# A change to a kernel

A Trainium2 kernel in raw Bass. Each change is traced through the code before it is run; then its result is given, and at the end why.

## The inputs

From the reference program:

~~~python
kernel_name = 'mk_flamingo_gated_d4_seqx_r8_c6f1cf'
~~~

The reference program's inputs, by name, type and shape:

~~~text
x: float32 [4, 256, 128]
ctx_1024: float32 [4, 256, 128]
mask_BxSxS2_bk0: bool [4, 256, 256]
g_xattn: float32 [4]
g_ffn: float32 [4]
L0_xattn_Wq: float32 [128, 128]
L0_xattn_Wk: float32 [128, 128]
L0_xattn_Wv: float32 [128, 128]
L0_xattn_Wo: float32 [128, 128]
L0_ffn_W_Q: float32 [128, 128]
L0_ffn_W_K: float32 [128, 128]
L0_ffn_W_O: float32 [128, 128]
L0_ffn_W_inv: float32 [128, 128]
L0_ffn_V_fwd: float32 [8, 128, 64]
L0_ffn_W_fwd: float32 [8, 128, 64]
L0_ffn_U_fwd: float32 [8, 128, 64]
L0_ffn_b_fwd: float32 [8, 128]
L0_ffn_V_inv: float32 [8, 128, 64]
L0_ffn_W_inv_exp: float32 [8, 128, 64]
L0_ffn_U_inv: float32 [8, 128, 64]
L0_ffn_b_inv: float32 [8, 128]
L0_ffn_router_w1: float32 [128, 128]
L0_ffn_router_b1: float32 [128]
L0_ffn_router_w2: float32 [8, 128]
L0_ffn_router_b2: float32 [8]
L0_ffn_alpha_bi: float32 []
L0_ffn_expert_bias: float32 [8]
L1_xattn_Wq: float32 [1024, 128]
L1_xattn_Wkv: float32 [2048, 128]
L1_xattn_Wo: float32 [128, 1024]
L1_xattn_nbias: float32 [1]
L1_ffn_centroids: float32 [8, 128]
L1_ffn_gamma: float32 [8, 128]
L1_ffn_beta: float32 [8, 128]
L1_ffn_W1: float32 [8, 512, 128]
L1_ffn_b1: float32 [8, 512]
L1_ffn_W2: float32 [8, 128, 512]
L1_ffn_b2: float32 [8, 128]
L2_ffn_kernel: float32 [128, 128]
L2_ffn_bias: float32 [128]
L2_ffn_a: float32 [128, 16]
L2_ffn_b: float32 [16, 128]
L3_xattn_ln_l_w: float32 [128]
L3_xattn_ln_l_b: float32 [128]
L3_xattn_ln_c_w: float32 [128]
L3_xattn_ln_c_b: float32 [128]
L3_xattn_Wq: float32 [128, 1024]
L3_xattn_Wkv: float32 [128, 2048]
L3_xattn_Wo: float32 [1024, 128]
L3_xattn_bo: float32 [128]
L3_ffn_gate_w: float32 [8, 128]
L3_ffn_gate_k: float32 [8, 128, 512]
L3_ffn_up_k: float32 [8, 128, 512]
L3_ffn_down_k: float32 [8, 512, 128]
L3_ffn_sh_gate: float32 [128, 256]
L3_ffn_sh_up: float32 [128, 256]
L3_ffn_sh_down: float32 [256, 128]
~~~

## The kernel

This version passes the check below. Parts that the changes do not touch are left out, as marked.

~~~python
from contextlib import ExitStack
import numpy as np
import concourse.bass as bass
from concourse import mybir
F32 = mybir.dt.float32
F32R = mybir.dt.float32r
U8 = mybir.dt.uint8
ALU = mybir.AluOpType
ACT = mybir.ActivationFunctionType
AX = mybir.AxisListType
P = 128
B, S, D = 4, 256, 128
T = B * S
# ... lines 14 to 17 left out
BLK = 32
GH = P // BLK
NG = H // GH
DH8 = D // H
DH = 64
NQ = 4
# ... lines 24 to 76 left out
    def at(self, call, i, k):
        return i * self.per + (call * self.per * self.passes + k + START)
def build(nc, x, ctx_tok, ctx_t, mask, small, wa0, wf0, wb1, wf1, sel, wb3, wf3, spreads, out):
    stack = ExitStack()
    with stack:
# ... lines 82 to 113 left out
        cap = raw_b[:, CAP:CAP + B * 2 * S].rearrange("p (b k q) -> p b k q", b=B, k=2)
# ... lines 115 to 121 left out
        ps = stack.enter_context(nc.psum_tensor("banks", [P, 8, HALF], F32))
        def bank(i, n=1):
            return ps[:, i, :] if n == 1 else ps[:, i:i + n, :].rearrange("p a b -> p (a b)")
        def half(t, h):
            return t[:, h * HALF:(h + 1) * HALF]
# ... lines 127 to 265 left out
        A = signals("a", NG, yp=4, y=4, v=2, mx=16, red=16, m2=2, mt=2, yf=2, s=8, p=8, pv=4,
                    raw=2, rt=2, att=2)
        s_acl = sem("a_tile_cleared")
        s_ainit = sem("a_cleared")
        s_aw, s_aq, s_ah, s_al, s_sel, s_ch = [sem("a_" + n) for n in (
            "weights_split", "projected", "projected_high", "projected_low", "selectors_copied", "context_high_copied")]
        a_y, a_yf, a_ky = wr[:, 0:1024], wr[:, 1024:2048], wr[:, 2048:4096]
        a_kh, a_kl = wr[:, 4096:5120], wr[:, 5120:6144]
        a_sel = wr[:, 6144:8192]
        a_w = (wr[:, 8192:8448], wr[:, 8448:8704])
        a_vall = wf[:, 0:1024]
        a_vg = wf[:, 1024:2048].rearrange("p (t j c) -> p t j c", t=NT, j=GH)
        a_p = [wf[:, 2048 + 1024 * k:3072 + 1024 * k] for k in range(2)]
        a_p += [raw_a[:, 6144 + 1024 * k:7168 + 1024 * k] for k in range(2)]
        a_m2 = wf[:, 4096:5120].rearrange("p (t j c) -> p t j c", t=NT, j=GH)
        a_raw = wf[:, 5120:6144]
        a_nm = wf[:, 6144:6176].rearrange("p (t j) -> p t j", t=NT)
        a_rec = wf[:, 6176:6208].rearrange("p (t j) -> p t j", t=NT)
        a_att = wf[:, 7168:8192].rearrange("p (t d) -> p t d", t=NT)
        a_att_t = wf[:, 1024:2048]
        STEPS = 2 * NG
        UNITS = (1, 0, 3, 2)
        def a_rows(j):
            return slice(BLK * j, BLK * (j + 1))
        def a_bank(x, k):
            return 2 * x + k if x < 2 else 4 + k
        def a_back(x):
            return 5 if x else 6
        def a_selector(k, g, low):
            at = ((k * NG + g) * 2 + low) * P
            return a_sel[:, at:at + P]
        def small_project_pe(pe):
            pe.wait_ge(s_aw, 2)
            for n in range(4):
                h, k = n // 2, n % 2
                if k:
                    pe.wait_ge(s_ctx, h + 1)
                else:
                    pe.wait_ge(s_xs, h + 1)
                src = (half(ch, h), half(cl, h)) if k else (half(xh, h), half(xl, h))
                mm3(bank(2 + n), [w[:, k * P:(k + 1) * P] for w in a_w], src).then_inc(s_aq, 1)
        def small_project_act(act):
            for n in range(4):
                act.wait_ge(s_aq, n + 1)
                nc.scalar.activation(half((xh, a_kh)[n % 2], n // 2), bank(2 + n), ACT.Copy).then_inc(s_ah, 1)
        def small_project_dve(dve):
            for n in range(4):
                dve.wait_ge(s_ah, n + 1)
                hi, lo = ((xh, xl), (a_kh, a_kl))[n % 2]
                nc.vector.tensor_tensor(half(lo, n // 2), bank(2 + n), half(hi, n // 2).bitcast(F32), ALU.subtract)\
                    .then_inc(s_al, 1)
        def small_pe(pe, c, m):
            def at(name, k):
                pe.wait_ge(A[name].sem, A[name].at(c, 0, k))
            def stream(n, k=5, at=0):
                for _ in range(n):
                    nc.tensor.matmul(ps[:, k, at:at + P], ident, ident, start=True, stop=True)
            def rows(x, k):
                g, h = x // 2, x % 2
                if x < 2:
                    if c == 0:
                        pe.wait_ge(s_al, 2 * h + k + 1)
                    else:
                        pe.wait_ge(s_xs, 2 * splits(m) + h + 1)
                elif c == 0 and x == 2:
                    pe.wait_ge(s_va, 1)
                hi, lo = (((xh, xl), (a_kh, a_kl)), ((xh, xl), (ch, cl)))[c][k]
                nc.tensor.matmul(bank(a_bank(x, k)), a_selector(k, g, 0), half(hi, h), start=True, stop=False)
                nc.tensor.matmul(bank(a_bank(x, k)), a_selector(k, g, 1), half(lo, h), start=False, stop=True)\
                    .then_inc(A["yp"].sem, 1)
            def maxima(x, n, beside=()):
                pair, j = n // GH, n % GH
                if n == 0:
                    at("y", 2 * x + 2)
                at("red", 8 * x + n - 1)
                for e in range(2):
                    t = 4 * (x % 2) + 2 * pair + e
                    last = nc.tensor.matmul(ps[:, 7 - n % 2, e * S:(e + 1) * S], a_y[a_rows(j), t * P:(t + 1) * P],
                                            half(a_ky, x % 4)[a_rows(j), pair * S:(pair + 1) * S],
                                            start=True, stop=True)
                    if e:
# ... lines 347 to 360 stand in the diff
                at("m2", x + 1)
                if x and x + 1 < STEPS:
                    at("y", 2 * (x + 1) + 2)
                elif x:
                    at("att", x - 1)
                for t in range(4):
                    last = nc.tensor.transpose(ps[:, a_back(x), t * P:(t + 1) * P],
                                               a_m2[:, 4 * (x % 2) + t, :, :].rearrange("p j c -> p (j c)"), ident)
                last.then_inc(A["mt"].sem, 1)
            def scores_ready(x, k):
                at("p", 4 * x + k - 1)
            def scores(x, k, *blocks):
                u = UNITS[k]
                b = u // 2
                for kb in blocks:
                    for j in range(2 * (u % 2), 2 * (u % 2) + 2):
                        last = nc.tensor.matmul(ps[:, j, kb * S:(kb + 1) * S],
                                                half(a_ky, x % 4)[a_rows(j), b * S + kb * P:b * S + (kb + 1) * P],
                                                half(a_yf, x % 2)[a_rows(j), b * S:(b + 1) * S],
                                                start=True, stop=True)
                if 1 in blocks:
                    last.then_inc(A["s"].sem, 1)
            def values(x, b):
                if b == 0:
                    at("v", x + 1)
                    at("raw", x)
                    if x + 2 < STEPS:
                        at("y", 2 * (x + 2) + 1)
                at("p", 4 * x + 2 * b + 2)
                for kb in range(2):
                    for j in range(GH):
                        last = nc.tensor.matmul(ps[a_rows(j), 4, b * S:(b + 1) * S],
                                                a_vg[:, 4 * (x % 2) + 2 * b + kb, j, :],
                                                a_p[2 * b + j // 2][:, (2 * (j % 2) + kb) * S:(2 * (j % 2) + kb + 1) * S],
                                                start=kb == 0, stop=kb == 1)
                last.then_inc(A["pv"].sem, 1)
            def sums_back(x):
                at("raw", x + 1)
                if x + 1 < STEPS:
                    at("yf", x + 2)
                else:
                    at("att", x)
                for t in range(4 * (x % 2), 4 * (x % 2) + 4):
                    last = nc.tensor.transpose(ps[:, 5, (t % 4) * P:(t % 4 + 1) * P],
                                               a_raw[:, t * P:(t + 1) * P], ident)
                last.then_inc(A["rt"].sem, 1)
            def slot(x):
                def more(n, *units):
                    for k in units:
                        scores_ready(x, k)
                    maxima(x + 1, n, [lambda e, k=k: scores(x, k, e) for k in units])
                def next_rows(k):
                    if x + 2 < STEPS:
                        if x and k:
                            at("att", x)
# ... lines 416 to 437 stand in the diff
                x = STEPS - 1
                at("yf", x + 1)
                for k in range(2):
                    scores_ready(x, k)
                    scores(x, k, 0, 1)
                sums_back(x - 1)
                if c == 0:
                    quant_pe(pe, 7)
                for k in range(2, 4):
                    scores_ready(x, k)
                    scores(x, k, 0, 1)
                if c == 0:
                    small_out_transposes(pe, 0)
                values(x, 0)
                if c == 0:
                    small_out_product(pe, 0)
                values(x, 1)
                sums_back(x)
                if c == 0:
                    f0_compose_small_pe(pe)
                    pe.wait_ge(s_qw, 1)
                    small_out_transposes(pe, 1)
                    f0_compose_first_pe(pe, 0)
                    small_out_product(pe, 1)
            def value_product(t):
                last = nc.tensor.matmul(ps[:, 4 + t // 4, (t % 4) * P:(t % 4 + 1) * P], out_t[:, t * P:(t + 1) * P],
                                        col("wv0"), start=True, stop=True)
                if t == NT - 1:
                    last.then_inc(s_vp, 1)
            def fill(n):
                if c == 0 and n < NT:
                    value_product(n)
                stream(2 if c or n >= NT else 1, 0)
            pe.wait_ge(s_sel, 2 * c + 2)
            for k in range(2):
                rows(0, k)
                stream(3, 6)
            for n in range(8):
                maxima(0, n)
                if n < 2:
                    rows(1, n)
                    if c:
                        stream(1, 0)
                else:
                    fill(n - 2)
            for n in range(6, 10):
                fill(n)
            maxima(1, 0)
            maxima_back(0)
            stream(6, 3)
            for x in range(STEPS - 1):
                slot(x)
            last_slot()
        def small_selectors(copy, k):
            return copy(a_sel[:, 1024 * k:1024 * (k + 1)], raw_b[:, RSEL[k]:RSEL[k] + 1024])
        def small_operands_act(act):
            act.wait_ge(ld["ctx_t"], 16)
            nc.scalar.activation(half(ch, 0), half(out_t, 0), ACT.Copy).then_inc(s_ch, 1)
            act.wait_ge(ld["a0"], 16)
            nc.scalar.activation(a_w[0], raw_a[:, RA0:RA0 + 2 * P], ACT.Copy).then_inc(s_aw, 1)
            nc.scalar.activation(half(ch, 1), half(out_t, 1), ACT.Copy).then_inc(s_ch, 1)
        def small_operands_pool(pool):
            pool.wait_ge(s_aw, 1)
            nc.gpsimd.tensor_tensor(a_w[1], raw_a[:, RA0:RA0 + 2 * P], a_w[0].bitcast(F32), ALU.subtract).then_inc(s_aw, 1)
            pool.wait_ge(ld["sel"], 32)
            for k in range(2):
                small_selectors(nc.gpsimd.tensor_copy, k).then_inc(s_sel, 1)
        def small_act(act, c):
            vsrc = a_vall if c == 0 else ctok[:, :, :].rearrange("p t d -> p (t d)")
            vsrc = vsrc.rearrange("p (t d) -> p t d", t=NT)
            def at(name, k):
                act.wait_ge(A[name].sem, A[name].at(c, 0, k))
            def stacked(x, k):
                at("yp", 2 * x + k + 1)
                src = bank(a_bank(x, k))
                if k:
                    if x >= 4:
                        at("s", 4 * (x - 4) + 4)
                    ins = nc.scalar.activation(half(a_ky, x % 4), src, ACT.Identity, bias=col("one_rows"))
                else:
                    if x >= 2:
                        at("yf", x - 1)
                    ins = nc.scalar.activation(half(a_y, x % 2), src, ACT.Copy)
                ins.then_inc(A["y"].sem, 1)
            def value_tiles(x):
                t = slice(4 * (x % 2), 4 * (x % 2) + 4)
                nc.scalar.activation(a_vg[:, t, :, 0:DH8],
                                     vsrc[:, t, (x // 2) * BLK:(x // 2 + 1) * BLK].rearrange("p t (j d) -> p t j d", j=GH),
                                     ACT.Copy).then_inc(A["v"].sem, 1)
            def sums(x):
                at("pv", 2 * x + 2)
                nc.scalar.activation(half(a_raw, x % 2), bank(4), ACT.Copy).then_inc(A["raw"].sem, 1)
            def weights(x, k):
                u = UNITS[k]
                at("s", 4 * x + k + 1)
                nc.scalar.activation(a_p[u], bank(2 * (u % 2), 2), ACT.Exp,
                                     scale=float(1.0 / np.sqrt(np.float32(DH8)))).then_inc(A["p"].sem, 1)
            def slot(x):
                ahead = x + 2 < STEPS
                if x:
# ... lines 538 to 546 stand in the diff
                    value_tiles(x + 1)
            for x in range(2):
                stacked(x, 0)
                stacked(x, 1)
            if c == 0:
                act.wait_ge(s_vp, 1)
                nc.scalar.activation(a_vall, bank(4, 2), ACT.Copy).then_inc(s_va, 1)
                act.wait_ge(s_va, 1)
            else:
                act.wait_ge(ld["ctx_tok"], 16)
            act.wait_ge(s_ainit, c + 1)
            for x in range(2):
                value_tiles(x)
            for x in range(STEPS):
                slot(x)
            if c:
                context_tiles_act(act, 0)
            sums(STEPS - 1)
            if c == 0:
                f0_compose_small_act(act)
                act.wait_ge(s_ot, 2)
                small_out_copy(lambda dst, src: nc.scalar.activation(dst, src, ACT.Copy), 1)
            else:
                context_tiles_act(act, 1)
        def small_pool(pool, c):
            for t in (a_m2, a_vg):
                nc.gpsimd.memset(t, 0.0).then_inc(s_acl, 1)
            pool.wait_ge(s_acl, 2 * (c + 1))
            nc.gpsimd.memset(a_vg[:, :, :, DH8:DH8 + 1], 1.0).then_inc(s_ainit, 1)
        def small_context_dve(dve):
            for h in range(2):
                dve.wait_ge(s_xf, h + 1)
                nc.vector.tensor_tensor(half(xl, h), bank(6 + h), half(xh, h).bitcast(F32), ALU.subtract).then_inc(s_xs, 1)
                dve.wait_ge(s_ch, h + 1)
                nc.vector.tensor_tensor(half(cl, h), half(out_t, h), half(ch, h).bitcast(F32), ALU.subtract).then_inc(s_ctx, 1)
        def small_dve(dve, order, c, queried, asides):
            def at(name, k):
                dve.wait_ge(A[name].sem, A[name].at(c, 0, k))
            def largest(x, n):
                t, j = 4 * (x % 2) + 2 * (n // GH), n % GH
                at("mx", 8 * x + n + 1)
                nc.vector.tensor_reduce(a_nm[:, t:t + 2, j], bank(7 - n % 2).rearrange("p (e k) -> p e k", e=2),
                                        AX.X, ALU.max, negate=True).then_inc(A["red"].sem, 1)
            def minus(x):
                h = x % 2
                at("red", 8 * x + 8)
                nm = a_nm[:, 4 * h:4 * h + 4, :]
                hi = a_m2[:, 4 * h:4 * h + 4, :, 24]
                lo = a_m2[:, 4 * h:4 * h + 4, :, 25]
                order.step(nc.vector.tensor_copy(hi.bitcast(F32R), nm))
                nc.vector.tensor_tensor(lo.bitcast(F32R), nm, hi, ALU.subtract).then_inc(A["m2"].sem, 1)
            def queries(x):
                at("mt", x + 1)
                nc.vector.tensor_tensor(half(a_yf, x % 2), bank(a_back(x)), half(a_y, x % 2).bitcast(F32), ALU.add)\
                    .then_inc(A["yf"].sem, 1)
            def normalise(x):
                at("rt", x + 1)
                h = x % 2
                sums = bank(5).rearrange("p (t j c) -> p t j c", t=4, j=GH)
                rec = a_rec[:, 4 * h:4 * h + 4, :]
                order.step(nc.vector.reciprocal(rec, sums[:, :, :, DH8]))
                nc.vector.tensor_tensor(
                    a_att[:, 4 * h:4 * h + 4, (x // 2) * BLK:(x // 2 + 1) * BLK].rearrange("p t (j d) -> p t j d", j=GH),
                    sums[:, :, :, 0:DH8], rec.unsqueeze(3).to_broadcast((P, 4, GH, DH8)), ALU.mult)\
                    .then_inc(A["att"].sem, 1)
            def slot(x):
                for n in range(2 if x else 1, 8):
                    largest(x + 1, n)
                    if x and n == 3:
                        normalise(x - 1)
# ... lines 617 to 625 stand in the diff
                asides[1]()
                normalise(STEPS - 1)
            for n in range(8):
                largest(0, n)
            dve.wait_ge(s_ainit, c + 1)
            minus(0)
            largest(1, 0)
            queries(0)
            queried()
            for x in range(STEPS - 1):
                slot(x)
            last_slot()
        def small_out_transposes(pe, h):
            pe.wait_ge(A["att"].sem, A["att"].at(0, NG, h - 1))
            for t in range(4 * h, 4 * h + 4):
                last = nc.tensor.transpose(ps[:, 6 + h, (t % 4) * P:(t % 4 + 1) * P], a_att[:, t, :], ident)
            last.then_inc(s_ot, 1)
        def small_out_product(pe, h):
            pe.wait_ge(s_oc, h + 1)
            tokens_half(a_att_t, col("wo0"), h)
        def small_out_copy(copy, h):
            copy(half(a_att_t, h), bank(6 + h)).then_inc(s_oc, 1)
        def context_sums(dve, order):
            dve.wait_ge(ld["ctx_tok"], 16)
            for h in range(2):
                norm_stats(order, 4 * h, Z[1], ctok)
                at = slice(4 * h, 4 * h + 4)
                nc.vector.tensor_scalar(Z[1].ve[:, at], Z[1].mv[:, at, 1], EPS, None, ALU.add).then_inc(s_cv, 1)
        def context_pool(pool):
            for h in range(2):
                at = slice(4 * h, 4 * h + 4)
                pool.wait_ge(s_cv, h + 1)
                nc.gpsimd.tensor_tensor(Z[1].rs[:, at], Z[1].ve[:, at], mhalf[:, :], ALU.pow).then_inc(s_cp, 1)
        def context_factors(dve, order):
            dve.wait_ge(s_cv, 2)
            dve.wait_ge(s_cp, 2)
            rs, ve = Z[1].rs[:, :], Z[1].ve[:, :]
            order.step(nc.vector.tensor_tensor(m2col, rs, rs, ALU.mult))
            order.step(nc.vector.scalar_tensor_tensor(out=m2col, in0=m2col, scalar=-0.5, in1=ve, op0=ALU.mult, op1=ALU.mult))
            order.step(nc.vector.scalar_tensor_tensor(out=rs, in0=m2col, scalar=1.5, in1=rs, op0=ALU.add, op1=ALU.mult))
            nc.vector.scalar_tensor_tensor(out=ve, in0=Z[1].mv[:, :, 0], scalar=-1.0, in1=rs, op0=ALU.mult, op1=ALU.mult)\
                .then_inc(s_cr, 1)
        def context_tiles_act(act, h):
            act.wait_ge(s_cr, 1)
            for t in range(4 * h, 4 * h + 4):
                nc.scalar.activation(ctok[:, t, :], ctok[:, t, :], ACT.Identity, bias=Z[1].ve[:, t:t + 1],
                                     scale=Z[1].rs[:, t:t + 1]).then_inc(s_cn, 1)
        def context_pe(pe):
            for h in range(2):
                for t in range(4 * h, 4 * h + 4):
                    pe.wait_ge(s_cn, t + 1)
                    last = nc.tensor.transpose(ps[:, 6 + h, (t % 4) * P:(t % 4 + 1) * P], ctok[:, t, :], ident)
                last.then_inc(s_xt, 1)
        def context_act(act, m):
            for h in range(2):
                act.wait_ge(s_xt, 2 * m + h + 1)
                w, b = col("ln_c_w"), col("ln_c_b")
                nc.scalar.activation(half(out_t, h), bank(6 + h), ACT.Identity, bias=b, scale=w)
                nc.scalar.activation(half(ch, h), bank(6 + h), ACT.Identity, bias=b, scale=w).then_inc(s_xf, 1)
        def context_low(dve, m, h):
            dve.wait_ge(s_xf, 2 * m + h + 1)
            nc.vector.tensor_tensor(half(cl, h), half(out_t, h), half(ch, h).bitcast(F32), ALU.subtract).then_inc(s_xs, 1)
        class Count:
            def __init__(self, name, total):
                self.sem, self.total = sem("w_" + name), total
            def wait(self, eng, c, n):
                if n > 0:
                    eng.wait_ge(self.sem, c * self.total + n)
        NG8 = 8 * NQ
        LAST = NQ - 1
        W = {n: Count(n, t) for n, t in dict(
            w=2 * NQ, qk=NG8, eh=NG8, el=NG8, vp=4 * NQ, va=4 * NQ, s=NG8, y=NG8, p=NG8, ps=NG8, pv=NG8, pvc=4 * NQ,
            dn=4 * NQ, rec=NQ, row=16 * LAST, rb=32 * LAST, sp=4, nm=4 * LAST, at=4, o=2 * NQ, acc=2 * NQ).items()}
        w_q = (wr[:, 0:1024], wr[:, 1024:2048])
        w_k = (wr[:, 2048:3072], wr[:, 3072:4096])
        w_w = [(wr[:, a:a + 768], wr[:, a + 768:a + 1536]) for a in (7680, 4096)]
        w_v = wf[:, 0:2048].rearrange("p (t c) -> p t c", t=NT)
        w_p = [wf[:, 2048 + 1024 * k:3072 + 1024 * k] for k in range(3)]
        w_ps = [wf[:, 5120 + 512 * k:5632 + 512 * k] for k in range(2)]
        w_side = [t[:, a:a + 4096] for t, a in ((raw_b, 8192), (raw_a, 4096))]
        w_rb = [s[:, 0:2048] for s in w_side]
        w_rows = nc.dram_tensor("reciprocal_rows", (2 * 8, S), F32, kind="Internal").ap()
        w_pv = [[[t[:, a + 512 * k:a + 512 * (k + 1)] for k in range(4)] for t, a in ((wf, 6144), (s, 2048))]
                for s in w_side]
        w_rec, w_den = xf[:, 0:S], xf[:, S:2 * S]
# ... lines 711 to 722 left out
        def wide_pe(pe, c, m, raw, r0):
            def at(name, n):
                W[name].wait(pe, c, n)
# ... lines 726 to 734 left out
            def scores(g):
                b = g % 4
                at("el", 2 * (g // 2) + 2)
                at("y", g - 1)
                for kb in range(2):
                    keys = slice(b * S + kb * P, b * S + (kb + 1) * P)
                    for n, (kt, qt) in enumerate(((0, 0), (0, 1), (1, 0))):
                        for h in range(2):
                            rows = slice(DH * h, DH * (h + 1))
                            last = nc.tensor.matmul(ps[:, 2 * (g % 2) + h, kb * S:(kb + 1) * S], w_k[kt][rows, keys],
                                                    w_q[qt][rows, b * S:(b + 1) * S], start=n == 0, stop=n == 2)
                last.then_inc(W["s"].sem, 1)
            def values(g):
# ... lines 748 to 752 left out
                for kb in range(2):
                    for h in range(2):
                        last = nc.tensor.matmul(ps[DH * h:DH * (h + 1), 4, (b % 2) * S:(b % 2 + 1) * S],
                                                w_v[:, 2 * b + kb, (2 * p + h) * DH:(2 * p + h + 1) * DH],
                                                w_p[g % 3][:, (2 * h + kb) * S:(2 * h + kb + 1) * S],
                                                start=kb == 0, stop=kb == 1)
                last.then_inc(W["pv"].sem, 1)
            def denominators(x):
# ... lines 761 to 764 left out
                for h in range(2):
                    for b in range(2):
                        r = BLK * (2 * h + b)
                        last = nc.tensor.matmul(ps[r:r + BLK, 5, 0:S], col("den_ones", BLK * k, BLK),
                                                w_ps[b][:, h * S:(h + 1) * S],
                                                start=k == 0, stop=k == 3, skip_group_check=True)
                last.then_inc(W["dn"].sem, 1)
            def spread(k):
                for b in range(2):
                    at_k = r0 + (2 * k + b) * P
                    last = nc.tensor.matmul(ps[:, k, b * S:(b + 1) * S], raw[:, at_k:at_k + P], w_rec, start=True, stop=True)
# ... lines 776 to 788 left out
            def pair(x):
                values(2 * x)
                values(2 * x + 1)
            def next_scores(x):
                scores(2 * x + 2)
                scores(2 * x + 3)
            def body(i):
                for k in range(4):
                    x = 4 * i + k
                    pair(x)
# ... lines 799 to 817 left out
            def last_body(i):
                x = 4 * i
                pair(x)
# ... lines 821 to 823 left out
                pair(x + 1)
# ... lines 825 to 828 left out
                pair(x + 2)
# ... lines 830 to 834 left out
                pair(x + 3)
# ... lines 836 to 847 left out
            scores(0)
            at("va", 4)
            scores(1)
# ... lines 851 to 854 left out
        def wide_act(act, c, func, bias):
            def at(name, n):
                W[name].wait(act, c, n)
# ... lines 858 to 879 left out
            def body(i):
                ahead = i < LAST
                for k in range(4):
# ... lines 883 to 888 left out
                    early = ahead and (k == 2 or k == 3 and i == 0)
# ... lines 890 to 895 left out
                    if ahead and k == 3 and i:
# ... lines 897 to 912 left out
                                        v[:, :, 1, :], ALU.add).then_inc(W["ps"].sem, 1)
# ... lines 914 to 927 left out
        def wide_spread(sp, c, raw, r0):
            for i in range(LAST):
# ... lines 930 to 933 left out
                for h in range(2):
                    rows = w_rows[8 * h:8 * (h + 1), :].rearrange("r q -> (r q)").unsqueeze(0)
                    sp.dma_start(w_rb[c][DH * h:DH * (h + 1), :], rows.to_broadcast((DH, 8 * S))).then_inc(W["rb"].sem, 16)
# ... lines 937 to 952 left out
        def wide_dve(dve, order, c, raw, r0, between, spare):
            def at(name, n):
                W[name].wait(dve, c, n)
# ... lines 956 to 975 left out
            def reciprocal(n):
# ... lines 977 to 979 left out
                if c == 0:
                    order.step(nc.vector.tensor_scalar(w_den, ps[:, 5, 0:S], IEPS, None, ALU.add))
                    nc.vector.reciprocal(w_rec, w_den).then_inc(W["rec"].sem, 1)
                else:
                    nc.vector.reciprocal(w_rec, ps[:, 5, 0:S]).then_inc(W["rec"].sem, 1)
# ... lines 985 to 989 left out
                nc.vector.tensor_tensor(v, v, bank(k), ALU.mult).then_inc(W["at"].sem, 1)
# ... lines 991 to 995 left out
            def pair(x):
                bound(2 * x + 2)
                bound(2 * x + 3)
            def body(i):
                for k in range(4):
                    x = 4 * i + k
                    low(x + 2)
                    pair(x)
                    if x == 0:
                        wide_weights(dve, c, 1, raw, r0)
                ahead = i + 2 < NQ
                if ahead:
# ... lines 1008 to 1010 left out
                if ahead:
# ... lines 1012 to 1015 left out
            def last_body(i):
                x = 4 * i
                low(x + 2)
                pair(x)
                low(x + 3)
                pair(x + 1)
                pair(x + 2)
# ... lines 1023 to 1059 left out
        def split_stack(order, w, at, last=False):
# ... lines 1061 to 1089 left out
        def logits_pe(src, w, k, at=0, ready=None):
# ... lines 1091 to 1166 left out
        def f0_pe(pe, m):
# ... lines 1168 to 1170 left out
            def at(i, name, k):
                pe.wait_ge(F[name].sem, F[name].at(0, i, k))
# ... lines 1173 to 1194 left out
            def body(i, ahead):
                for n in range(4):
                    if n == 2 and not ahead:
                        biases()
                    out(i, n)
                    if n < 2 or ahead:
# ... lines 1201 to 1245 left out
        def f0_dve(dve, order):
            dve.wait_ge(s_pcl, 3)
            for b in range(B):
                order.done(nc.vector.tensor_tensor_scan(f_cum[:, b * S:(b + 1) * S], f_ones, xf[:, b * S:(b + 1) * S],
# ... lines 1250 to 1253 left out
            def at(i, name, k):
                dve.wait_ge(F[name].sem, F[name].at(0, i, k))
# ... lines 1256 to 1271 left out
            def body(i, ahead):
                for n in range(4):
                    if n < 2 or ahead:
                        weigh(i, n + 2)
                    if n < 2 and ahead:
# ... lines 1277 to 1315 left out
        def passes(eng, body, stacked=None):
            if stacked is not None:
                body(0, False, stacked)
            with eng.Fori(0 if stacked is None else 1, PASSES - 1) as i:
                body(i, False)
            body(PASSES - 1, True)
        def f1_shifts_pe(pe, experts):
            pe.wait_ge(ld["f1"], 16)
            for e in experts:
                for f in range(NF):
                    last = nc.tensor.matmul(ps[:, 5, S + e * NF + f:S + e * NF + f + 1],
# ... lines 1327 to 1329 left out
        def f1_pe(pe, m):
# ... lines 1331 to 1337 left out
            def body(i, last_pass, stacked=None):
                def at(name, k):
                    pe.wait_ge(G[name].sem, G[name].at(0, i, k))
# ... lines 1341 to 1348 left out
                for n in range(16):
                    if n + 2 < 16 or not last_pass:
                        up(i, n + 2)
                    if n == 2 and stacked is not None:
                        stacked()
                    if n % 8 == (3 if stacked is not None and n < 8 else 2):
# ... lines 1355 to 1374 left out
        def f1_act(act):
            def body(i, last_pass, stacked=None):
                def at(name, k):
                    act.wait_ge(G[name].sem, G[name].at(0, i, k))
                for n in range(16):
                    s, f = n // 8, n % 4
                    if n == 2 and stacked is not None:
# ... lines 1382 to 1385 left out
                    if n == 4 and stacked is not None:
                        stacked()
# ... lines 1388 to 1390 left out
                    if n % 8 == (5 if stacked is not None and n < 8 else 4):
# ... lines 1392 to 1429 left out
        def f1_shifts_dve(dve):
            dve.wait_ge(s_gb, 3)
            b1 = col("b1")
            nc.vector.tensor_tensor(b1, b1, ps[:, 5, S:S + E * NF], ALU.add).then_inc(s_gd, 1)
# ... lines 1434 to 1447 left out
                def at(name, k):
                    dve.wait_ge(G[name].sem, G[name].at(0, i, k))
# ... lines 1450 to 1516 left out
        def f3_pe(pe, m):
# ... lines 1518 to 1531 left out
            def body(i, last_pass, shared, stacked=False):
                steps = SHARED if shared else FULL
                def at(name, k):
                    pe.wait_ge(K[name].sem, K[name].at(0, i, k))
# ... lines 1536 to 1550 left out
                for n in range(len(steps)):
                    if n + 2 < len(steps) or not shared:
                        up(i, n + 2, shared or (last_pass and n + 2 >= 16))
                    if n == 2 and stacked:
# ... lines 1555 to 1576 left out
        def f3_act(act):
            softmax_act(act, 2)
            def at(i, name, k):
                act.wait_ge(K[name].sem, K[name].at(0, i, k))
# ... lines 1581 to 1588 left out
            def body(i, last_pass, stacked=None):
                for n in range(1, 20 if last_pass else 17):
                    gates(i, n)
                    high(i, n - 1)
                    if n == 4 and stacked is not None:
                        stacked()
# ... lines 1595 to 1643 left out
            def at(i, name, k):
                dve.wait_ge(K[name].sem, K[name].at(0, i, k))
# ... lines 1646 to 1793 left out
        def _(dve):
            order = Order(dve, s_dve)
            start(dve, (A, "red m2 yf att"), (F, "w z"), (G, "w al t"),
# ... lines 1797 to 1895 left out
def selectors():
    a = np.zeros((P, 2, NG, 2, P), np.float32)
    for k, reps in enumerate((((0, 1), (2,)), ((0, 2), (1,)))):
        for low in range(2):
            for rep in reps[low]:
                for h in range(H):
                    for d in range(DH8):
                        a[h * DH8 + d, k, h // GH, low, BLK * (h % GH) + DH8 * rep + d] = 1
    return a.reshape(P, 4 * NG * P)
def kernel(**inputs):
# ... lines 1906 to 1915 left out
    return np.ascontiguousarray(got.transpose(1, 0, 2)).reshape(B, S, D)
def layout(v):
# ... lines 1918 to 1920 left out
        at, width = SMALL[name]
# ... lines 1922 to 1995 left out
    arrays = dict(
        x=tokens_first(v["x"]), ctx_tok=tokens_first(c), ctx_t=np.ascontiguousarray(c.reshape(T, D).T),
        mask=np.ascontiguousarray(v["mask_BxSxS2_bk0"].reshape(B, S, 2, P).transpose(3, 0, 2, 1)).reshape(P, 2 * T),
# ... lines 1999 to 2009 left out
~~~

## The check

Each version is built for the chip and then run in the instruction-level simulator with its race detector on. The run must end, and the outputs must be finite and agree with the reference within bounds. A version can fail by a data race, a semaphore race, a deadlock, NaN or inf, wrong values, a read of memory that it has not written, or a refusal by the build. The simulator fills memory that was never written with NaN and refuses most reads of bytes that still belong to an earlier tile.

## Change 1, to the kernel above

~~~diff
--- before.py
+++ after.py
@@ -347,14 +347,17 @@
                         last.then_inc(A["mx"].sem, 1)
                     for side in beside:
                         side(e)
-            def first_maxima(x):
-                at("y", 2 * x + 2)
-                at("red", 8 * x)
+            def maxima_pair(x, n):
+                pair, j = n // GH, n % GH
+                if n == 0:
+                    at("y", 2 * x + 2)
+                at("red", 8 * x + n)
                 for e in range(2):
-                    t = 4 * (x % 2) + e
-                    for n in range(2):
-                        last = nc.tensor.matmul(ps[:, 7 - n, e * S:(e + 1) * S], a_y[a_rows(n), t * P:(t + 1) * P],
-                                                half(a_ky, x % 4)[a_rows(n), 0:S], start=True, stop=True)
+                    t = 4 * (x % 2) + 2 * pair + e
+                    for k in range(2):
+                        last = nc.tensor.matmul(ps[:, 7 - k, e * S:(e + 1) * S], a_y[a_rows(j + k), t * P:(t + 1) * P],
+                                                half(a_ky, x % 4)[a_rows(j + k), pair * S:(pair + 1) * S],
+                                                start=True, stop=True)
                         if e:
                             last.then_inc(A["mx"].sem, 1)
             def maxima_back(x):
@@ -416,22 +419,28 @@
                         elif x:
                             at("raw", x)
                         rows(x + 2, k)
+                if x == 0:
+                    at("yf", 1)
+                    more(1)
+                maxima_pair(x + 1, 2)
                 at("yf", x + 1)
-                if x == 0:
-                    more(1)
-                more(2, 0)
-                more(3, 1)
+                for k in range(2):
+                    scores_ready(x, k)
+                for kb in range(2):
+                    for k in range(2):
+                        scores(x, k, kb)
                 if x:
                     sums_back(x - 1)
-                more(4)
-                more(5, 2)
                 next_rows(0)
+                maxima_pair(x + 1, 4)
+                scores_ready(x, 2)
+                scores(x, 2, 0, 1)
                 next_rows(1)
                 more(6, 3)
                 more(7)
                 values(x, 0)
                 if x + 2 < STEPS:
-                    first_maxima(x + 2)
+                    maxima_pair(x + 2, 0)
                 maxima_back(x + 1)
                 values(x, 1)
             def last_slot():
@@ -538,9 +547,10 @@
                     sums(x - 1)
                 weights(x, 0)
                 weights(x, 1)
+                if ahead:
+                    stacked(x + 2, 0)
                 weights(x, 2)
                 if ahead:
-                    stacked(x + 2, 0)
                     stacked(x + 2, 1)
                 weights(x, 3)
                 if x and x + 1 < STEPS:
@@ -617,9 +627,8 @@
                 minus(x + 1)
                 if x + 2 < STEPS:
                     largest(x + 2, 0)
+                    largest(x + 2, 1)
                 queries(x + 1)
-                if x + 2 < STEPS:
-                    largest(x + 2, 1)
             def last_slot():
                 asides[0]()
                 normalise(STEPS - 2)
~~~

### Trace

1. The diff, hunk by hunk.
- PE, `first_maxima(x)` becomes `maxima_pair(x, n)`: two maxima in banks 7 and 6, waits on `y` and `red`, increments `mx`.
- PE `slot(x)`: maxima 2,3 and 4,5 become pairs; the `yf` wait follows the first pair; scores 0 and 1 (banks 2,3 and 0,1) interleave by block; `next_rows(0)` (bank 4) moves ahead of maxima 4.
- PE: `first_maxima(x + 2)` becomes `maxima_pair(x + 2, 0)`.
- ACT `slot`: `stacked(x + 2, 0)` moves ahead of `weights(x, 2)`; bank 4, `a_y`, `y`.
- DVE `slot`: `largest(x + 2, 1)` moves ahead of `queries(x + 1)`; bank 6, `a_nm`, `red`.

2. Indices of `maxima_pair`. With n=2, pair=0 and j=2, so rows 2 and 3; with n=4, pair=1 and j=0, so rows 0 and 1; with n=0, rows 0 and 1 as formerly. `ps[:, 7 - k, ...]` gives bank 7 for even n and bank 6 for odd n, matching `bank(7 - n % 2)` in `largest`. `mx` rises at e=1, first for k=0 and then for k=1. `largest` waits `8 * x + n + 1`, so the first increment belongs to n and the second to n+1. The numbering holds.

3. Does the pair overwrite a bank still being read? It waits `at("red", 8 * x + n)`. For step 1, n=2 that is red 10, meaning reductions 0..9 are finished, the last being `largest(1, 1)` on bank 6. For n=4 it is 12, after `largest(1, 3)`. The following `more(6, 3)` waits 8+5=13, covering n=4 in bank 7, and `more(7)` waits 14, covering n=5 in bank 6. Both banks are free at each write.

4. Row tiles. The Trainium skill's PSUM page warns that two TensorE writes from different row tiles into one bank collide. Inside a pair, bank 7 takes only row tile j and bank 6 only j+1. The next pair changes tiles only behind a `red` wait, which follows completed `mx` matmuls. In `scores`, bank j takes only `a_rows(j)`: banks 2,3, then 0,1, then the same again for block 1. Interleaving introduces no mixed tile in a bank.

5. Interleaved scores. Before them stand `scores_ready(x, 0)` and `(x, 1)`: p 4x-1 and 4x. Bank pair 2,3 was last read by `weights(x-1, 2)`, which is p 4x-1, and pair 0,1 by `weights(x-1, 3)`, p 4x. Blocks use separate columns with `start=True, stop=True`, so no partial sum is lost. `s` is incremented only when `1 in blocks`, first for k=0, then k=1; ACT waits 4x+1 and 4x+2. Each `s` increment follows block 0 in issue order, and the skill's tensor page gives matmul completion in program order. k=2 then waits p 4x+1, the read of banks 2,3.

6. Is the later `yf` wait harmful? `a_back(0)` is bank 6, read by `queries(0)`. At x=0 the code waits `at("yf", 1)` before `more(1)`, which writes bank 6. For x>=1, `a_back` is bank 5, while the pair touches 7 and 6. Its `a_y` half (x+1)%2 is guarded by y 2(x+1)+2, waited at n=0 in the preceding slot or prologue. `scores` reads `a_yf` only after `at("yf", x + 1)`. This suspicion is answered by the retained first wait.

7. Does the earlier `next_rows(0)` strike bank 4? For x=3 it waits raw 3, so `sums(2)` has read bank 4. For x=0, c=0, `rows(2, 0)` waits `s_va` 1, after the copy of banks 4,5. For c=1 there is no direct wait, but PE has already passed `yf`, `p` and `red` waits of this call, so ACT and DVE have gone through their earlier work. `values(x, 0)` writes bank 4 only behind raw x and y 2(x+2)+1, which is the moved `stacked`.

8. Bank 5 in x=3. `sums_back(2)` waits raw 3 and yf 4, the latter being the end of the `queries(3)` read. `rows(5, 1)` waits att 3, after `normalise(2)`. `maxima_back(4)` waits y 12, after `stacked(5, 1)`. In x=6, `maxima_back(7)` waits att 6 from `normalise(5)`. Each user is separated from its predecessor.

9. The moved ACT instruction. `stacked(5, 0)` overwrites half 1 of `a_y`, read by maxima of step 3 and `queries(3)`. It waits yf 4, which implies `maxima_back(3)` and all earlier PE matmuls are complete. The maxima now running are step 4's, on half 0. Its source has yp 11 from `rows(5, 0)`. `y` still rises in order 11, 12, so no count changes meaning.

10. Can PE and ACT lock each other? In slot 3 PE needs p 12, raw 3, then p 13 for score 2, then att 3. ACT does `sums(2)` (pv 6, issued at the end of slot 2), weights 0 and 1 (s 13, 14), then stacked. Its rows precede score 2 on PE and need only raw 3, already given. PE's `rows(5, 1)` needs att 3, which DVE gives after largest 2,3 and rt 3; both stand earlier on PE. ACT then has s 15, yp 12 and s 16 in PE order, except that y 12 is awaited by PE only after s 16. No cycle forms.

11. Can DVE lock PE? In slot 2 PE issues pair (4, 0), then `maxima_back(3)`. DVE does `minus(3)`, largest (4,0), (4,1), `queries(3)`. The pair waits red 32, given before `minus(3)`, and y 10. Both `mx` counts precede the back transpose, so the moved `largest` does not wait on anything behind it. Then PE wants red 34, now available even before `queries(3)`. At x=0 the pair needs red 10, which DVE gives after `queries(0)` and `queried()`. The body of `queried` is left out; nothing printed makes it depend on step 0's scores.

12. `a_nm`. `largest(x + 2, 1)` writes the half of x%2; `minus(x + 1)` reads the other, and `queries` reads none. `minus(x)` has its m2 waited on by PE before mt x+1, long before this write. There is no overlap.

13. Edges. In x=6, `x + 2 < STEPS` is false, so neither pair (8, 0) nor `largest(8, ...)` exists, and `ahead` is false on ACT. Total `mx` and `red` stay 64 per call, `y` 16 and `s` 32. `values` still waits p 4x+2 and 4x+4, and `a_p` reuse is behind pv in `sums`. The only printed call of `first_maxima` was replaced.

14. Weighing. The riskiest access is `maxima_pair(x + 1, 2)` before the `yf` wait, closed by `at("red", 8 * x + n)` and, for bank 6 at the start, by `at("yf", 1)`. The moved `stacked` is closed by `at("yf", x - 1)` and its `yp` wait. The residual doubt is the omitted callback. No fault is found; a clean run is expected.

Verdict before the run: it passes the check (chance of passing: 90 in 100).

### Result

The version passed the check. It also gave the right result on a Trainium2 chip.

## Why change 1 passed

A near version failed with a data race:

~~~text
PsumBankConflict: PSUM bank conflict (core 0): DVE READ(banks) and the earlier PE WRITE(banks) both use PSUM bank 6, partitions 0-31, and nothing orders them: the earlier instruction is PE instruction #84 and engine DVE is only synchronized with PE instructions through #76.
Prior Instruction I-4683 :  PE Matmult out=[dt.float32@banks_set+3328:[[4096, 128], [1, 256]]] in=[dt.float32r@work_split_set+305664:[[9472, 32], [1, 256]], dt.float32r@work_split_set+303744:[[9472, 32], [1, 128]]] start_tensor_calc=True stop_tensor_calc=True tile_size=(32, 128) tile_position=(32, 0)  update:S[a_mx]++1
[cut]
~~~

From that version to this one:

~~~diff
--- before.py
+++ after.py
@@ -421,4 +421,5 @@
                         rows(x + 2, k)
                 if x == 0:
+                    at("yf", 1)
                     more(1)
                 maxima_pair(x + 1, 2)
~~~

The easiest place to break is the first slot. `a_back(0)` is bank 6, so `maxima_back(0)` puts its transposes there, and `queries(0)` reads that bank on DVE after waiting only for `mt`. `more(1)` then writes `ps[:, 7 - n % 2, ...]`, bank 6 again. Its own wait, `at("red", 8 * x + n - 1)`, is red 8 there, which DVE reaches before `queries(0)`. The general `at("yf", x + 1)` now stands after this write, so the added `at("yf", 1)` alone holds it back until `queries(0)` has finished.

The near version lacks just that line. Its message names a PE write at offset 3328, which is 6 * 512 + 256, at `tile_position=(32, 0)` with `a_mx`++. That is bank 6, e = 1, rows of j = 1: `maxima(1, 1)`. DVE is ordered only through PE #76. Six stream matmuls and the e = 0 matmul lead from there to #84, so #76 fits the last transpose of `maxima_back(0)`. The DVE reader is not named; it is likely `queries(0)`. The message gives the checker's ordering rule. The Trainium skill's PSUM page says that two engines on one bank and quadrant at once raise a hardware error.

The trace in hindsight. The forecast was right. Step 6 decided it: it found bank 6 shared by `maxima_back(0)`, `queries(0)` and `more(1)`, and closed it with `at("yf", 1)`, the line whose absence fails in the near version. One detail is overstated: step 7, "PE has already passed `yf`, `p` and `red` waits of this call". At x = 0 the `p` waits are for counts -1 and 0, none of this call's increments; the waits on this call's `A` counts already passed are y 4, m2 1, yf 1 and red 10. The `queried()` body in step 11 and the earlier bank 4 users of the second call in step 7 rested partly on left-out lines; the pass settles both for the checker.

To carry over. When a wait is moved later past other matmuls, list every write it used to cover and compare its PSUM bank with the banks another engine is still reading. Include first-trip special cases, such as a step whose result goes to a different bank.
